# A change to a kernel

A Trainium2 kernel in raw Bass. Each change is traced through the code before it is run; then its result is given, and at the end why.

## The inputs

From the reference program:

~~~python
kernel_name = 'mk_seq_postln_d2_jaxref_r8_da7a6e'
~~~

The reference program's inputs, by name, type and shape:

~~~text
L0_attn_x: float32 [2, 2048, 128]
L0_attn_ln_g: float32 [128]
L0_attn_ln_b: float32 [128]
L0_attn_f_in_w: float32 [512, 128]
L0_attn_f_conv_w: float32 [256, 4]
L0_attn_f_conv_b: float32 [256]
L0_attn_f_xproj_w: float32 [96, 256]
L0_attn_f_dt_w: float32 [256, 64]
L0_attn_f_dt_b: float32 [256]
L0_attn_f_Alog: float32 [256, 16]
L0_attn_f_D: float32 [256]
L0_attn_f_out_w: float32 [128, 256]
L0_attn_b_in_w: float32 [512, 128]
L0_attn_b_conv_w: float32 [256, 4]
L0_attn_b_conv_b: float32 [256]
L0_attn_b_xproj_w: float32 [96, 256]
L0_attn_b_dt_w: float32 [256, 64]
L0_attn_b_dt_b: float32 [256]
L0_attn_b_Alog: float32 [256, 16]
L0_attn_b_D: float32 [256]
L0_attn_b_out_w: float32 [128, 256]
L0_ffn_router_w: float32 [128, 8]
L0_ffn_up_w: float32 [7, 128, 512]
L0_ffn_gate_w: float32 [7, 128, 512]
L0_ffn_down_w: float32 [7, 512, 128]
L0_ffn_shared_up_w: float32 [128, 512]
L0_ffn_shared_gate_w: float32 [128, 512]
L0_ffn_shared_down_w: float32 [512, 128]
L1_attn_w_qkv: float32 [128, 512]
L1_attn_b_qkv: float32 [512]
L1_attn_w_g: float32 [128, 256]
L1_attn_b_g: float32 [256]
L1_attn_w_p: float32 [256, 128]
L1_attn_b_p: float32 [128]
L1_ffn_Wr: float32 [8, 128]
L1_ffn_br: float32 [8]
L1_ffn_W1: float32 [8, 512, 128]
L1_ffn_b1: float32 [8, 512]
L1_ffn_W2: float32 [8, 128, 512]
L1_ffn_b2: float32 [8, 128]
~~~

## The kernel

This version passes the check below. Parts that the changes do not touch are left out, as marked.

~~~python
import concourse.bass as bass
from concourse import mybir
from contextlib import ExitStack
import numpy as np
F32, BF16, U32, I32 = mybir.dt.float32, mybir.dt.bfloat16, mybir.dt.uint32, mybir.dt.int32
ALU, ACT, AX = mybir.AluOpType, mybir.ActivationFunctionType, mybir.AxisListType
ds = bass.ds
P = 128
B, T, D = 2, 2048, 128
NT = B * T // P
TB = T // P
DI, NS, RK, TAPS = 256, 16, 64, 4
HALO = TAPS - 1
CH = 512
NCH = B * T // CH
HF = DI // P
FF, NE = 512, 8
FK = FF // P
ST = NT + NE - 1
NH, DK, DV = 8, 16, 32
EV = NH * DV
EPS = 1e-5
# ... lines 23 to 32 left out
FACTORS = ((0.9233720474324719, 0.5983295270873473), (-0.5618955766453696, 1.062684925042419))
# ... lines 34 to 39 left out
W_CB = W_O + HF * D
W_DB = W_CB + HF
W_D = W_DB + HF
W_A = W_D + HF
# ... lines 44 to 54 left out
def by_batch(t):
    return t.rearrange("p (b c) d -> p b c d", b=B)
def build(nc, a, out):
    pe, v, act, g, sy = nc.tensor, nc.vector, nc.scalar, nc.gpsimd, nc.sync
    with ExitStack() as ctx:
        def sem(name):
            return ctx.enter_context(nc.semaphore(name))
# ... lines 62 to 65 left out
        def sb(scope, name, shape, dt=F32):
            return scope.enter_context(nc.sbuf_tensor(unused(name), shape, dt))
# ... lines 68 to 77 left out
        bx = sb(ctx, "residual", [P, NT, D])
# ... lines 79 to 81 left out
        stats = sb(ctx, "stats", [P, NT, 6])
        moments = sb(ctx, "moments", [P, NT, 2])
# ... lines 84 to 87 left out
        ytoken = nc.dram_tensor("ytoken", ((NT + ST) * P, D), F32, kind="Internal").ap()
        s_x = [sem(f"x_in{k}") for k in range(4)]
        s_const, s_eps = sem("const_in"), sem("eps_set")
        s_stats, s_mom, s_root = sem("tile_stats"), sem("moments_made"), sem("roots_made")
        s_rstd, s_shift = sem("rstd_made"), sem("shift_made")
        s_nv, s_ns, s_ng = sem("normed_by_vector"), sem("normed_by_scalar"), sem("normed_by_gpsimd")
        count = {"stats": 0, "mom": 0, "root": 0, "rstd": 0, "shift": 0, "nv": 0, "ns": 0, "ng": 0}
        def vector_stats(tiles):
            for t in tiles:
                v.bn_stats(stats[:, t, :], bx[:, t, :]).then_inc(s_stats, 1)
            count["stats"] += len(tiles)
        def vector_moments(tiles):
            v.wait_ge(s_stats, count["stats"])
            for t in tiles:
                i = v.bn_aggr(moments[:, t, :], stats[:, t, :])
            i.then_inc(s_mom, 1)
            count["mom"] += 1
        def scalar_roots(tiles):
            t = slice(tiles[0], tiles[-1] + 1)
            act.wait_ge(s_mom, count["mom"])
            act.activation(rstd[:, t], moments[:, t, 1], ACT.Sqrt, bias=eps[:, 0:1]).then_inc(s_root, 1)
            count["root"] += 1
        def vector_rstd(tiles):
            t = slice(tiles[0], tiles[-1] + 1)
            v.wait_ge(s_root, count["root"])
            v.reciprocal(rstd[:, t], rstd[:, t]).then_inc(s_rstd, 1)
            count["rstd"] += 1
        def vector_shift(tiles):
            t = slice(tiles[0], tiles[-1] + 1)
            v.wait_ge(s_rstd, count["rstd"])
            v.scalar_tensor_tensor(shift[:, t], moments[:, t, 0], -1.0, rstd[:, t], ALU.mult, ALU.mult).then_inc(s_shift, 1)
            count["shift"] += 1
        def scalar_normed(xn, tiles):
            act.wait_ge(s_shift, count["shift"])
            for t in tiles:
                act.activation(xn[:, t, 0:D], bx[:, t, :], ACT.Identity, bias=shift[:, t:t + 1],
                               scale=rstd[:, t:t + 1]).then_inc(s_ns, 1)
            count["ns"] += len(tiles)
# ... lines 126 to 129 left out
            count["nv"] += len(tiles)
# ... lines 131 to 135 left out
            count["ng"] += len(tiles)
        def normalise_all(xn):
            every = range(NT)
            scalar_roots(every)
            vector_rstd(every)
            vector_shift(every)
            vector_normed(xn, [t for t in every if t % 8 in (0, 2, 4, 6)])
            scalar_normed(xn, [t for t in every if t % 8 in (1, 3, 5)])
            gpsimd_normed(xn, [t for t in every if t % 8 == 7])
        def layer0_mamba():
# ... lines 146 to 162 left out
            with ExitStack() as k:
# ... lines 164 to 189 left out
                def load_vector(xs):
# ... lines 191 to 193 left out
                    for q in range(4):
                        tiles = range(q * NT // 4, (q + 1) * NT // 4)
# ... lines 196 to 220 left out
                def turn_scalar(pt):
# ... lines 222 to 225 left out
                    for e, (ci, kt, u) in enumerate(turn_order()):
                        act.wait_ge(s_xturn, e + 1)
                        col = HALO + (ci * 4 + kt) * P
                        act.activation(xt[:, u, col:col + P], pt[e % 4][:, 0:P], ACT.Identity,
                                       bias=lnp[:, 1:2], scale=lnp[:, 0:1]).then_inc(s_xt, 1)
                    for i in range(2):
                        act.wait_ge(s_w[i], 48)
                        act.activation(wd[i][:, W_A:W_N], wd[i][:, W_A:W_N], ACT.Exp).then_inc(s_wexp, 1)
                        for h in range(HF):
                            act.activation(dd[i][:, h, :], ident[:, :], ACT.Identity,
                                           scale=wd[i][:, W_D + h:W_D + h + 1]).then_inc(s_diag, 1)
# ... lines 237 to 278 left out
                def tokens(m, t):
                    b, first = m // 2 // (NCH // B), m // 2 % (NCH // B) * CH
# ... lines 281 to 290 left out
                def made(by, s):
# ... lines 292 to 395 left out
                def mamba_scalar():
                    def keep_pre(k, j):
# ... lines 398 to 404 left out
                        bias = wd[m % 2][:, W_CB + j:W_CB + j + 1] if j < HF else 0.0
# ... lines 406 to 424 left out
                    def relu_abs(m, h):
                        bias = wd[m % 2][:, W_DB + h:W_DB + h + 1]
# ... lines 427 to 431 left out
                    def sigmoid(m):
                        act.wait_ge(s_ra, 2 * m + 2)
                        act.activation(ab[:, :, :], ab[:, :, :], ACT.Sigmoid, scale=-1.0,
                                       bias=keep[:, NCH + len(FACTORS):NCH + len(FACTORS) + 1]).then_inc(s_z2, 1)
                        act.wait_ge(s_z2, m + 1)
                        act.activation(ww[:, :, :], ab[:, :, :], ACT.Square).then_inc(s_zz, 1)
                    def square(m, f):
                        act.wait_ge(s_zz, m + 1)
                        for h in range(HF):
# ... lines 441 to 443 left out
                            act.activation(pa[i % SLOTS][:, :], ww[:, h, :], ACT.Square, scale=SPREAD,
                                           bias=keep[:, NCH + f:NCH + f + 1]).then_inc(s_slot, 1)
# ... lines 446 to 475 left out
                    def decays(s):
# ... lines 477 to 479 left out
                        for h in range(HF):
# ... lines 481 to 483 left out
                            act.activation(pa[i % SLOTS][:, :], dt[m % 2][:, h, :], ACT.Exp,
                                           scale=wd[m % 2][:, W_A + h * NS + n:W_A + h * NS + n + 1]).then_inc(s_slot, 1)
# ... lines 486 to 500 left out
                def mamba_vector():
# ... lines 502 to 543 left out
                    def scan(s):
# ... lines 545 to 549 left out
                        first = m // 2 % (NCH // B) == 0
# ... lines 551 to 590 left out
                def mamba_gpsimd():
                    def dt_times_u(m):
# ... lines 593 to 597 left out
                        g.tensor_tensor(dtu[m % 2][:, :, :], dt[m % 2][:, :, :], uz[m % 2][:, 0:HF, :], ALU.mult).then_inc(s_dtu, 1)
                    def inflow(s):
# ... lines 600 to 607 left out
                        g.tensor_tensor(hh[s % HHS][:, :, :], dtu[m % 2][:, :, :],
                                        bs[i // BG][:, i % BG, :].unsqueeze(1).broadcast_to([P, HF, CH]), ALU.mult).then_inc(s_gdb, 1)
                    def times_c(s):
# ... lines 611 to 616 left out
                        g.tensor_tensor(hc[s % HCS][:, :, :], hh[s % HHS][:, :, :], cs[j % 2][:, s % CG, :].unsqueeze(1).broadcast_to([P, HF, CH]),
                                        ALU.mult).then_inc(s_hc, 1)
# ... lines 619 to 626 left out
                def mamba_sync():
# ... lines 628 to 637 left out
                    def b_in(m, r):
# ... lines 639 to 641 left out
                        if m >= 1:
                            sy.wait_ge(s_gdb, made(BY_G, (m - 1) * NS + own[-1]))
# ... lines 644 to 663 left out
        s_rt, s_re = sem("router_in"), sem("experts_in")
# ... lines 665 to 667 left out
        s_back = [sem(f"back_in{i}") for i in range(4)]
# ... lines 669 to 674 left out
        s_wup, s_wgate = sem("up_weights_kept"), sem("gate_weights_kept")
        s_ht, s_yo, s_ys = sem("hidden_made"), sem("y_made"), sem("y_kept")
# ... lines 677 to 687 stand in the diff
                rc = sb(k, "rc", [P, RC_N])
                before = sb(k, "before", [P, P], BF16)
                every = sb(k, "every", [P, P], BF16)
                rw = sb(k, "rw", [P, NE])
                lg = sb(k, "lg", [P, NT, NE])
                hot = sb(k, "hot", [P, NT, NE])
                hot_b = sb(k, "hot_b", [P, NT, NE], BF16)
                work_ = sb(k, "work", [P, NT, NE])
# ... lines 696 to 702 stand in the diff
                exf = sb(k, "exf", [P, ST])
                expert = sb(k, "expert", [P, ST], I32)
                pos = sb(k, "pos", [P, NT], U32)
                token = sb(k, "token", [P, ST], U32)
# ... lines 707 to 714 left out
                if glu:
                    xall = flat(ysort[:, 0:NT, :])
# ... lines 717 to 726 left out
                def weights_sync():
                    sy.dma_start(rw[:, :], a[f"rw{layer}"]).then_inc(s_rt, 16)
                    sy.dma_start(before[:, :], a["before"]).then_inc(s_rt, 16)
                    sy.dma_start(every[:, :], a["every"]).then_inc(s_rt, 16)
                    if not glu:
# ... lines 732 to 735 left out
                    if glu:
                        sy.dma_start(ws[:, :], a["shared_w"]).then_inc(s_shared, 16)
                    sy.dma_start(wx[:, 0:4, :], a[f"l{layer}_w"][:, 0:4, :]).then_inc(s_re, 16)
                    sy.dma_start(wx[:, 4:last, :], a[f"l{layer}_w"][:, 4:last, :]).then_inc(s_re, 16)
                    load_more()
                def sorted_sync():
                    sy.wait_ge(s_scat[layer], 16 * NT)
                    for s in range(4):
                        t = slice(s * ST // 4, (s + 1) * ST // 4)
# ... lines 745 to 754 stand in the diff
                    e.wait_ge(s_ng, ng)
                x_made = (count["nv"], count["ns"], count["ng"])
                def router_tensor():
                    x_ready(pe, *x_made)
                    pe.wait_ge(s_rt, small)
                    for first in (0, 4):
                        for u in range(4):
                            gg = first + u
                            if gg >= 4:
                                pe.wait_ge(s_gxt, G4 + gg - 3)
                            for kt in range(4):
                                i = pe.transpose(p_tr[u][:, kt * P:(kt + 1) * P], x1[:, gg * 4 + kt, :], ident[:, :])
# ... lines 767 to 776 left out
                def router_scalar():
                    for first in (0, 4):
                        for u in range(4):
# ... lines 780 to 785 left out
                            act.activation(xt4[u][:, :], p_tr[u][:, :], ACT.Identity).then_inc(s_gxt, 1)
                        if glu:
                            for u in range(4):
                                act.wait_ge(s_gxt, G4 + first + u + 1)
                                act.activation(xall[:, (first + u) * 4 * P:(first + u + 1) * 4 * P], xt4[u][:, :],
                                               ACT.Identity).then_inc(s_gall, 1)
                def router_vector():
# ... lines 793 to 796 left out
                    for gg in range(8):
# ... lines 798 to 801 left out
                        else:
                            v.tensor_tensor(dst, src, brb[:, :].unsqueeze(1).broadcast_to([P, 4, NE]), ALU.add).then_inc(s_lg, 1)
# ... lines 804 to 809 left out
                def place_vector():
# ... lines 811 to 826 left out
                    v.wait_ge(s_rank, layer + 1)
# ... lines 828 to 916 left out
                def tiles_tensor():
                    def load(j):
                        regs, tiles = group(j)
# ... lines 920 to 965 left out
                def tiles_scalar():
                    def kept_up(j):
                        if j % 4 == 0:
                            regs, tiles = group(j)
# ... lines 970 to 989 left out
                    act.wait_ge(s_expert, layer + 1)
                    act.wait_ge(s_re, 32 * (layer + 1))
# ... lines 992 to 1009 left out
                def tiles_vector():
                    def load(j):
                        regs, tiles = group(j)
# ... lines 1013 to 1022 left out
                    def hidden(j):
                        if j >= 2:
                            v.wait_ge(s_yo, J0 + j - 1)
                        if glu:
                            v.wait_ge(s_sg, J0 + j + 1)
                            v.tensor_tensor(ht[j % 2][:, :], pu[j % 2][:, :], sg[j % 2][:, :], ALU.mult).then_inc(s_ht, 1)
# ... lines 1029 to 1035 left out
                    def kept_y(j):
                        if not glu:
                            v.wait_ge(s_yo, J0 + j + 1)
                            e = expert_of(j)
                            v.tensor_tensor(ysort[:, j, :], p_y[j % 2][:, 0:P], flat(b2[:, ds(e, 1), :]), ALU.add).then_inc(s_ys, 1)
                    v.wait_ge(s_expert, layer + 1)
# ... lines 1042 to 1048 left out
                    v.wait_ge(s_xsort[layer], 64)
                    v.tensor_copy(token[:, :], xsort[:, :, D]).then_inc(s_token, 1)
# ... lines 1051 to 1054 left out
                    for j in range(ST):
                        if not glu and j + 2 < ST and (j + 2) % 4 == 0:
                            load(j + 2)
                        if j + 2 < ST:
                            hidden(j + 2)
                        if glu and j + 4 < ST:
                            kept_gate(j + 4)
                        kept_y(j)
                def return_gpsimd():
                    g.wait_ge(s_token, layer + 1)
                    for j in range(ST):
                        g.wait_ge(s_ys, J0 + j + 1)
                        g.indirect_dma_start(out=ytoken, out_offset=bass.IndirectOffsetOnAxis(ap=token[:, j:j + 1], axis=0),
                                             in_=ysort[:, j, :], in_offset=None).then_inc(s_ret[layer], 16)
# ... lines 1069 to 1083 stand in the diff
                    t = slice(s * per, (s + 1) * per)
                    sy.wait_ge(s_ns, count["ns"])
                    sy.dma_start(out[:, t, :], x1[:, t, :]).then_inc(s_out, 16)
# ... lines 1087 to 1095 left out
                load_last()
                if glu:
# ... lines 1098 to 1100 left out
                more_vector()
                tiles_tensor()
                tiles_scalar()
# ... lines 1104 to 1122 stand in the diff
            s_rq, s_rk, s_qs, s_qx, s_q2, s_ks, s_k2 = (sem("q_rotated"), sem("k_rotated"), sem("q_summed"), sem("q_by_head"),
                                                        sem("q_decayed"), sem("k_summed"), sem("k_decayed"))
            s_v, s_vb, s_g, s_gt = sem("v_made"), sem("v_kept"), sem("g_made"), sem("gate_made")
            s_sc, s_dc, s_in = sem("scores_made"), sem("scores_decayed"), sem("outputs_made")
            s_k2T, s_k2t, s_kv, s_acc, s_mask = (sem("k_turned"), sem("k_kept"), sem("kv_made"), sem("kv_summed"), sem("state_made"))
# ... lines 1128 to 1136 stand in the diff
                mean4 = sb(k, "mean4", [P, 4])
                block = sb(k, "block", [P, EV])
# ... lines 1139 to 1149 left out
                gt = two("gt", [P, 2, B * C])
                sm = [sb(k, f"sm{r}", [P, B, 2, C]) for r in range(4)]
# ... lines 1152 to 1163 stand in the diff
                        sy.dma_start(dst, a[src]).then_inc(s_small, 16)
                def retention_tensor():
                    def turn_x(c):
                        if c >= 1:
# ... lines 1168 to 1173 stand in the diff
                    def project_q(c):
                        pe.wait_ge(s_xtr, c + 1)
                        if c >= 1:
                            pe.wait_ge(s_gt, c)
                        for r in range(2):
                            i = pe.matmul(p_q[:, r * B * C:(r + 1) * B * C], wqk[:, r * D:(r + 1) * D], xt_[c % 2][:, :], start=True, stop=True)
                        i.then_inc(s_q, 1)
                    def project_k(c):
# ... lines 1182 to 1185 left out
                        for r in range(2):
                            i = pe.matmul(p_k[:, r * B * C:(r + 1) * B * C], wqk[:, (2 + r) * D:(3 + r) * D], xt_[c % 2][:, :],
# ... lines 1188 to 1213 left out
                    def outputs(c, j):
                        if j == 0:
                            pe.wait_ge(s_q2, c + 1)
                            pe.wait_ge(s_mask, c) if c >= 1 else pe.wait_ge(s_state0, 1)
# ... lines 1218 to 1228 left out
                    def turn_k(c):
                        pe.wait_ge(s_k2, c + 1)
                        pe.wait_ge(s_xtr, min(c + 2, TB))
# ... lines 1232 to 1242 left out
                    def variance(c):
                        pe.wait_ge(s_og2, c + 1)
                        pe.wait_ge(s_acc, c + 1)
                        for j in range(2):
                            for b in range(B):
                                at = 4 * (j * B + b)
                                i = pe.matmul(p_kv[:, at:at + 4], og2[:, j, b, :], mean4[:, :], start=True, stop=True)
                        i.then_inc(s_var, 1)
                    def widen(c):
                        pe.wait_ge(s_root, c + 1)
                        for at in range(2 * B):
                            i = pe.matmul(p_kv[:, at * C:(at + 1) * C], flat(rw[:, at * 4:(at + 1) * 4, :]), ident[:, :],
                                          start=True, stop=True)
                        i.then_inc(s_wide, 1)
                    def project_out(c):
                        pe.wait_ge(s_gy, c + 1)
                        pe.wait_ge(s_rk, min(c + 3, TB))
                        for b in range(B):
# ... lines 1261 to 1268 stand in the diff
                    project_k(0)
                    turn_x(1)
                    pe.wait_ge(s_centre, 6)
# ... lines 1272 to 1274 left out
                    for c in range(TB):
# ... lines 1276 to 1278 left out
                        if c + 1 < TB:
# ... lines 1280 to 1299 left out
                def retention_scalar():
                    def kept_x(c):
# ... lines 1302 to 1304 left out
                        act.activation(xt_[c % 2][:, :], p_turn[:, 0:B * P], ACT.Identity).then_inc(s_xtr, 1)
                    def kept_k(c):
# ... lines 1307 to 1309 left out
                        act.activation(k2t[c % 2][:, :, :], view(p_turn, B, P, 256), ACT.Identity).then_inc(s_k2t, 1)
                    def squares(c):
                        act.wait_ge(s_in, 2 * c + 2)
                        if c >= 1:
# ... lines 1314 to 1323 stand in the diff
                            act.wait_ge(s_t1, c - 1)
# ... lines 1325 to 1344 stand in the diff
                        if c >= 1:
                            v.wait_ge(s_summed, c)
                        for r, part in enumerate((ra[j], rb[j])):
                            i = v.scalar_tensor_tensor(part[:, :, :], view(bnk, B, C, r * B * C), bqk[:, 2 * j + r:2 * j + r + 1],
                                                       over_b(rot[:, 2 * j + r, c * C:(c + 1) * C]), ALU.add, ALU.mult)
# ... lines 1350 to 1354 left out
                    def kept_v(c):
# ... lines 1356 to 1359 left out
                        v.tensor_tensor(vb[c % 2][:, :, :], view(p_v, B, EV), bv[:, :].unsqueeze(1).broadcast_to([P, B, EV]),
                                        ALU.add).then_inc(s_vb, 1)
                    def decayed(c, s):
                        for u in range(2):
# ... lines 1364 to 1367 left out
                            v.tensor_tensor(sm[r][:, :, :, :].rearrange("p b m c -> p b (m c)"), view(p_s[u], B, 2 * C),
                                            flat(decay[:, 2 * r:2 * r + 2, :]).unsqueeze(1).broadcast_to([P, B, 2 * C]),
                                            ALU.mult).then_inc(s_dc, 1)
                    def summed(c):
# ... lines 1372 to 1374 left out
                        v.scalar_tensor_tensor(acc[:, :, :], acc[:, :, :], gam[:, 0:1], view(p_kv, B, EV), ALU.mult, ALU.add).then_inc(s_acc, 1)
                    def gated(c):
                        v.wait_ge(s_og2, c + 1)
# ... lines 1378 to 1389 stand in the diff
                        if c >= 1:
                            v.wait_ge(s_po, c)
# ... lines 1392 to 1405 stand in the diff
                    rotate_k(0)
                    kept_v(0)
                    v.wait_ge(s_small, 96)
                    for c in range(TB):
# ... lines 1410 to 1432 stand in the diff
                        if c >= 2:
                            g.wait_ge(s_sc, 4 * (c - 1))
                            g.wait_ge(s_in, 2 * (c - 1))
                        g.tensor_tensor(qr[c % 2][:, :, :], ra[0][:, :, :], rb[0][:, :, :], ALU.add).then_inc(s_qs, 1)
                        g.wait_ge(s_qs, c + 1)
                        g.tensor_tensor(qx[c % 2][:, :, :, :], qr[c % 2][:, :, :].unsqueeze(2).broadcast_to([P, B, 2, C]),
                                        heads2[:, :].unsqueeze(1).unsqueeze(3).broadcast_to([P, B, 2, C]), ALU.mult).then_inc(s_qx, 1)
# ... lines 1440 to 1442 left out
                        g.tensor_tensor(kr[c % 2][:, :, :], ra[1][:, :, :], rb[1][:, :, :], ALU.add).then_inc(s_ks, 1)
                        g.tensor_tensor(q2[c % 2][:, :, :], qr[c % 2][:, :, :], over_b(edge[:, 0, :]), ALU.mult).then_inc(s_q2, 1)
                        g.wait_ge(s_ks, c + 1)
                        g.tensor_tensor(k2[c % 2][:, :, :], kr[c % 2][:, :, :], over_b(edge[:, 1, :]), ALU.mult).then_inc(s_k2, 1)
                    def masked(c):
                        g.wait_ge(s_acc, c + 1)
# ... lines 1449 to 1469 stand in the diff
                retention_vector()
                retention_gpsimd()
# ... lines 1472 to 1474 left out
        with ExitStack() as k:
            xn = sb(k, "xn", [P, NT, D + 1])
# ... lines 1477 to 1482 stand in the diff
                shapes = {"wqk": [P, 4 * D], "wv": [P, EV], "wg": [P, EV], "wp": [P, 2, D], "bqk": [P, 4], "bv": [P, EV], "bg": [P, 2],
                          "bp": [P, D]}
                held = [sb(k_rot, n, shape) for n, shape in shapes.items()]
                def tables_sync():
                    for (n, shape), t in zip(shapes.items(), held):
                        dst = t[:, :, :] if len(shape) == 3 else t[:, :]
                        sy.dma_start(dst, a[n].partition_broadcast(P) if n in ("bv", "bp") else a[n]).then_inc(s_tab, 16)
                def rotations_sync():
                    for r in range(4):
                        sy.wait_ge(s_ys, 8 * r + 1)
                        sy.dma_start(rot[:, r, :], a["rot"][:, r, :]).then_inc(s_rot, 16)
                means = [sb(k_rot, f"head_mean{u}", [P, NH]) for u in range(2)]
                def centre_vector():
                    v.wait_ge(s_tab, 128)
                    by_head = [t[:, :].rearrange("p (h d) -> p h d", h=NH) for t in (held[1], held[5])]
                    for t, m in zip(by_head, means):
                        v.tensor_reduce(m[:, :], t, AX.X, ALU.add).then_inc(s_centre, 1)
                    v.wait_ge(s_centre, 2)
                    for m in means:
                        v.tensor_scalar(m[:, :], m[:, :], 1.0 / DV, None, ALU.mult).then_inc(s_centre, 1)
# ... lines 1503 to 1512 stand in the diff
    k["keep"] = np.broadcast_to(keep, (P, len(keep)))
    k["number"] = (np.arange(NT)[None, :] * P + np.arange(P)[:, None]).astype(np.float32)
    k["pads"] = np.zeros((ST * P, D + 1), np.float32)
    k["pads"][:, D] = NT * P + np.arange(ST * P)
# ... lines 1517 to 1521 left out
    row = np.concatenate([NE - np.arange(NE), run.reshape(-1), P * np.arange(NT), np.ones(NE), np.arange(ST + 3)])
    f32 = np.float32
    pos = np.arange(T, dtype=f32)
    scale = ((np.arange(0, D, 2, dtype=f32) + f32(0.4 * D)) / f32(1.4 * D))[:, None] ** (pos[None, :] / f32(512.0))
    angle = (f32(1.0) / f32(10000.0) ** (np.arange(D // 2, dtype=f32) / f32(D // 2)))[:, None] * pos[None, :]
# ... lines 1527 to 1589 left out
~~~

## The check

Each version is built for the chip and then run in the instruction-level simulator with its race detector on. The run must end, and the outputs must be finite and agree with the reference within bounds. A version can fail by a data race, a semaphore race, a deadlock, NaN or inf, wrong values, a read of memory that it has not written, or a refusal by the build. The simulator fills memory that was never written with NaN and refuses most reads of bytes that still belong to an earlier tile. The race detector takes semaphore waits and drains, with what follows from them, as order. Queue order serves between TensorE's matmuls and transposes, except in the row-tile case below; on another engine it does not order a compute instruction's write after an earlier compute instruction's read, whatever the distance. It also counts as data races, when nothing orders them, two engines on one PSUM bank and 32-partition quadrant, reads included; two matmuls from different row tiles of one tiling mode into one bank and quadrant; and two Pool instructions in which different Q7 cores both read or both write the same 16 partitions, the cores being counted from each operand's start partition. A wait on an engine's compute instruction covers its earlier compute instructions. Most reads of SBUF or PSUM bytes last written under another tensor's name are refused, padding included.

## Change 1, to the kernel above

~~~diff
--- before.py
+++ after.py
@@ -677,11 +677,10 @@
         s_zero, s_bxq = sem("pad_zeroed"), sem("expert_added")
         s_out = sem("out_stored")
         routed = {"route": 0, "zero": 0, "bxq": 0, "back": 0}
-        def experts(glu, layer, xn, load_more, load_last, more_vector):
+        def experts(glu, layer, xn, ysort, factor2, load_more, load_last, more_vector):
             with ExitStack() as k:
                 q = (2 if glu else 1) * FF
                 xsort = sb(k, "xsort", [P, ST, D + 1])
-                ysort = sb(k, "ysort", [P, ST, D])
                 back = ysort[:, 0:NT, :]
                 wx = sb(k, "wx", [P, NE, q + FF])
                 x1 = xn[:, :, 0:D]
@@ -696,7 +695,6 @@
                 incl = sb(k, "incl", [P, NE, NT])
                 tot = sb(k, "tot", [P, NE, NT])
                 top = sb(k, "top", [P, NT])
-                factor2 = sb(k, "factor2", [P, NT])
                 tiles_of = sb(k, "tiles_of", [P, NE])
                 ends = sb(k, "ends", [P, NE])
                 cmp_ = sb(k, "cmp", [P, ST, NE])
@@ -745,10 +743,11 @@
                         sy.dma_start(xsort[:, t, :], xsorted[layer].rearrange("(t p) d -> p t d", p=P)[:, t, :]).then_inc(s_xsort[layer], 16)
                 per = NT // 4
                 def back_sync():
+                    tokens = ytoken.rearrange("(t p) d -> p t d", p=P)
                     sy.wait_ge(s_ret[layer], 16 * ST)
                     for s in range(4):
-                        sy.dma_start(back[:, s * per:(s + 1) * per, :],
-                                     ytoken.rearrange("(t p) d -> p t d", p=P)[:, s * per:(s + 1) * per, :]).then_inc(s_back[s], 16)
+                        for first, n in [(b * TB + 4 * s, 4) for b in range(B)] if glu else [(s * per, per)]:
+                            sy.dma_start(back[:, first:first + n, :], tokens[:, first:first + n, :]).then_inc(s_back[s], 16)
                 def x_ready(e, nv, ns, ng):
                     e.wait_ge(s_nv, nv)
                     e.wait_ge(s_ns, ns)
@@ -1069,15 +1068,9 @@
                 def added_vector(s):
                     mine = range(s * per, (s + 1) * per)
                     t = slice(s * per, (s + 1) * per)
-                    v.wait_ge(s_back[s], 16 * (layer + 1))
-                    if glu:
-                        for one in mine:
-                            i = v.scalar_tensor_tensor(bx[:, one, :], back[:, one, :], factor2[:, one:one + 1], bx[:, one, :],
-                                                       ALU.mult, ALU.add)
-                    else:
-                        i = v.tensor_tensor(bx[:, t, :], x1[:, t, :], back[:, t, :], ALU.add)
-                    i.then_inc(s_bxq, 1)
-                    v.wait_ge(s_bxq, layer * 4 + s + 1)
+                    v.wait_ge(s_back[s], 16 * B + 16)
+                    v.tensor_tensor(bx[:, t, :], x1[:, t, :], back[:, t, :], ALU.add).then_inc(s_bxq, 1)
+                    v.wait_ge(s_bxq, s + 1)
                     vector_stats(mine)
                     vector_moments(mine)
                 def out_sync(s):
@@ -1104,19 +1097,18 @@
                 tiles_vector()
                 return_gpsimd()
                 back_sync()
-                for s in range(4):
-                    mine = range(s * per, (s + 1) * per)
-                    added_vector(s)
-                    scalar_roots(mine)
-                    vector_rstd(mine)
-                    vector_shift(mine)
-                    scalar_normed(xn, mine)
-                    if not glu:
+                if not glu:
+                    for s in range(4):
+                        mine = range(s * per, (s + 1) * per)
+                        added_vector(s)
+                        scalar_roots(mine)
+                        vector_rstd(mine)
+                        vector_shift(mine)
+                        scalar_normed(xn, mine)
                         out_sync(s)
-                if not glu:
                     sy.wait_ge(s_out, 64)
                 phase_end()
-        def layer1_retention(rot, held, s_tab, s_rot, s_centre, xn):
+        def layer1_retention(rot, held, s_tab, s_rot, s_centre, xn, back, factor2):
             x1 = xn[:, :, 0:D]
             s_small, s_state0, s_bp = sem("retention_in"), sem("state_zeroed"), sem("bias_added")
             s_xT, s_xtr, s_q, s_k = sem("x_c_turned"), sem("x_c_kept"), sem("q_made"), sem("k_made")
@@ -1128,9 +1120,14 @@
             s_og2, s_var, s_root, s_rs, s_wide = (sem("squares_made"), sem("variance_made"), sem("spread_root"), sem("spread_step"),
                                                   sem("spread_wide"))
             s_t1, s_gy, s_po, s_res = sem("gated_out"), sem("gated_y"), sem("out_made"), sem("res_added")
+            s_iadd, s_ist, s_imo, s_ost, s_omo = (sem("experts_added"), sem("in_stats"), sem("in_moments"), sem("out_stats"),
+                                                  sem("out_moments"))
+            s_inv, s_inv0, s_ish0, s_lr0, s_lr, s_ish, s_xin, s_xout, s_xlast = (sem("spread_plus_eps"), sem("first_spread"), sem("first_eps"), sem("first_roots"),
+                                                                sem("norm_roots"), sem("in_shift"), sem("x_normed"), sem("out_normed"), sem("last_normed"))
             with ExitStack() as k:
                 wqk, wv, wg, wp, bqk, bv, bg, bp = held
                 C = P
+                FIRST = 4
                 decay = sb(k, "decay", [P, NH, C])
                 edge = sb(k, "edge", [P, 2, C])
                 heads2 = sb(k, "heads2", [P, 2])
@@ -1152,12 +1149,25 @@
                 og2 = sb(k, "og2", [P, 2, B, C])
                 t1 = sb(k, "t1", [P, 2 * B * C])
                 gy = sb(k, "gy", [P, 2, B, C])
-                rs = sb(k, "rs", [P, B * NH])
+                rs = sb(k, "rs", [P, B * NH + 2 * B])
+                lr = [sb(k, f"lr{u}", [P, 2 * B]) for u in range(2)]
+                ish = [sb(k, f"ish{u}", [P, B]) for u in range(2)]
+                lr0 = sb(k, "lr0", [P, B, FIRST])
+                ish0 = sb(k, "ish0", [P, B, FIRST])
                 rw = sb(k, "rw", [P, B * NH, DV])
                 p_turn, p_q, p_k, p_v, p_s0, p_s1, p_out, p_kv = [bank(k, f"pr{u}") for u in range(8)]
                 p_s = (p_s0, p_s1)
                 over_b = lambda t: t.unsqueeze(1).broadcast_to([P, B, C])
-                x_made = (count["nv"], count["ns"], count["ng"])
+                means = moments[:, :, 0].rearrange("p (b c) -> p b c", b=B)
+                variances = moments[:, :, 1].rearrange("p (b c) -> p b c", b=B)
+                def tiles_of(c):
+                    return [b * TB + c for b in range(B)]
+                def ahead(c):
+                    return c + 3 if 1 <= c < TB - 3 else TB - 2 if c == TB else None
+                def behind(c):
+                    return c - 3 if 3 <= c <= TB else TB - 1 if c == TB + 1 else None
+                def spreads(c):
+                    return sum((1 <= t <= TB) + (ahead(t) is not None) + (behind(t) is not None) for t in range(c + 1))
                 def retention_sync():
                     for dst, src in ((edge[:, :, :], "edge"), (heads2[:, :], "heads2"), (mean4[:, :], "mean4"), (block[:, :], "block"),
                                      (gam[:, :], "gam"), (decay[:, :, :], "decay")):
@@ -1168,6 +1178,7 @@
                             pe.wait_ge(s_xtr, c)
                         if c >= 2:
                             pe.wait_ge(s_k2t, c - 1)
+                        pe.wait_ge(s_xin, c + 1)
                         for b in range(B):
                             i = pe.transpose(p_turn[:, b * P:(b + 1) * P], x1[:, b * TB + c, :], ident[:, :])
                         i.then_inc(s_xT, 1)
@@ -1261,8 +1272,6 @@
                             for j in range(2):
                                 i = pe.matmul(p_k[:, b * P:(b + 1) * P], gy[:, j, b, :], wp[:, j, :], start=j == 0, stop=j == 1)
                         i.then_inc(s_po, 1)
-                    pe.wait_ge(s_nv, x_made[0])
-                    pe.wait_ge(s_ns, x_made[1])
                     pe.wait_ge(s_tab, 128)
                     turn_x(0)
                     project_q(0)
@@ -1314,10 +1323,25 @@
                             act.wait_ge(s_var, c)
                         act.activation(og2[:, :, :, :].rearrange("p j b c -> p (j b c)"), p_out[:, :], ACT.Square).then_inc(s_og2, 1)
                     def root(c):
-                        act.wait_ge(s_rs, 2 * c + 2)
+                        act.wait_ge(s_rs, c + 2)
                         if c >= 1:
                             act.wait_ge(s_wide, c)
-                        act.activation(rw[:, :, :], rs[:, :].unsqueeze(2).broadcast_to([P, B * NH, DV]), ACT.Sqrt).then_inc(s_root, 1)
+                        act.activation(rw[:, :, :], rs[:, 0:B * NH].unsqueeze(2).broadcast_to([P, B * NH, DV]), ACT.Sqrt).then_inc(s_root, 1)
+                    def norm_roots(c):
+                        act.wait_ge(s_rs, c + 1)
+                        if c >= 5:
+                            act.wait_ge(s_xout, c - 4)
+                        act.activation(lr[c % 2][:, :], rs[:, B * NH:], ACT.Sqrt).then_inc(s_lr, 1)
+                    def normed_in(c):
+                        if c < FIRST:
+                            act.wait_ge(s_ish, 1)
+                            scale, shift_ = lr0[:, :, c], ish0[:, :, c]
+                        else:
+                            act.wait_ge(s_ish, c - 2)
+                            scale, shift_ = lr[(c - 3) % 2][:, 0:B], ish[(c - 3) % 2][:, :]
+                        for b, t in enumerate(tiles_of(c)):
+                            i = act.activation(xn[:, t, 0:D], bx[:, t, :], ACT.Identity, bias=shift_[:, b:b + 1], scale=scale[:, b:b + 1])
+                        i.then_inc(s_xin, 1)
                     def gates(c):
                         act.wait_ge(s_g, c + 1)
                         if c >= 2:
@@ -1325,20 +1349,31 @@
                         for j in range(2):
                             i = act.activation(gt[c % 2][:, j, :], p_q[:, j * B * C:(j + 1) * B * C], ACT.Silu, bias=bg[:, j:j + 1])
                         i.then_inc(s_gt, 1)
+                    act.wait_ge(s_inv0, 2)
+                    act.activation(lr0[:, :, :], lr0[:, :, :], ACT.Sqrt).then_inc(s_lr0, 1)
+                    normed_in(0)
+                    normed_in(1)
                     kept_x(0)
+                    normed_in(2)
+                    normed_in(3)
                     kept_x(1)
                     gates(0)
                     for c in range(TB):
                         if c >= 1:
                             squares(c - 1)
                             root(c - 1)
+                        norm_roots(c)
                         kept_k(c)
+                        if 1 <= c < TB - 3:
+                            normed_in(c + 3)
                         if c + 2 < TB:
                             kept_x(c + 2)
                         if c + 1 < TB:
                             gates(c + 1)
                     squares(TB - 1)
                     root(TB - 1)
+                    norm_roots(TB)
+                    norm_roots(TB + 1)
                 def retention_vector():
                     def rotate(c, j, bnk, s_made, s_summed, s_turned):
                         v.wait_ge(s_made, c + 1)
@@ -1378,12 +1413,52 @@
                         v.wait_ge(s_gt, c + 1)
                         v.tensor_tensor(t1[:, :], p_out[:, :], flat(gt[c % 2][:, :, :]), ALU.mult).then_inc(s_t1, 1)
                     def inverse(c):
-                        v.wait_ge(s_var, c + 1)
-                        if c >= 1:
-                            v.wait_ge(s_root, c)
-                        v.tensor_scalar(rs[:, :], p_kv[:, 0:B * NH], EPS, None, ALU.add).then_inc(s_rs, 1)
-                        v.wait_ge(s_rs, 2 * c + 1)
+                        if c >= 1:
+                            v.wait_ge(s_lr, c)
+                        for chunk, s_made, at in ((ahead(c), s_imo, 0), (behind(c), s_omo, B)):
+                            if chunk is not None:
+                                if at == 0 and c < TB:
+                                    v.wait_ge(s_imo, chunk - FIRST + 1)
+                                else:
+                                    v.wait_ge(s_omo, chunk + 1)
+                                v.tensor_scalar(rs[:, B * NH + at:B * NH + at + B], variances[:, :, chunk], EPS, None, ALU.add).then_inc(s_inv, 1)
+                        if 1 <= c <= TB:
+                            v.wait_ge(s_var, c)
+                            v.tensor_scalar(rs[:, 0:B * NH], p_kv[:, 0:B * NH], EPS, None, ALU.add).then_inc(s_inv, 1)
+                        if spreads(c):
+                            v.wait_ge(s_inv, spreads(c))
                         v.reciprocal(rs[:, :], rs[:, :]).then_inc(s_rs, 1)
+                    def in_shift(c):
+                        v.wait_ge(s_lr, c + 1)
+                        if c >= 3:
+                            v.wait_ge(s_xin, c + 2)
+                        v.scalar_tensor_tensor(ish[c % 2][:, :], means[:, :, ahead(c)], -1.0, lr[c % 2][:, 0:B], ALU.mult, ALU.mult).then_inc(s_ish, 1)
+                    def experts_in(chunks):
+                        tiles = [t for c in chunks for t in tiles_of(c)]
+                        v.wait_ge(s_back[chunks[-1] // 4], 16 * B)
+                        for t in tiles:
+                            i = v.scalar_tensor_tensor(bx[:, t, :], back[:, t, :], factor2[:, t:t + 1], bx[:, t, :], ALU.mult, ALU.add)
+                        i.then_inc(s_iadd, 1)
+                        made = max(chunks[-1] - FIRST + 2, 1)
+                        v.wait_ge(s_iadd, made)
+                        for t in tiles:
+                            i = v.bn_stats(stats[:, t, :], bx[:, t, :])
+                        i.then_inc(s_ist, 1)
+                        v.wait_ge(s_ist, made)
+                        for t in tiles:
+                            i = v.bn_aggr(moments[:, t, :], stats[:, t, :])
+                        i.then_inc(s_imo if chunks[0] >= FIRST else s_inv0, 1)
+                    def out_moments(c):
+                        v.wait_ge(s_ost, c + 1)
+                        for t in tiles_of(c):
+                            i = v.bn_aggr(moments[:, t, :], stats[:, t, :])
+                        i.then_inc(s_omo, 1)
+                    def normed_last(c, turn_, at):
+                        v.wait_ge(s_lr, turn_ + 1)
+                        for b, t in enumerate(tiles_of(c)):
+                            i = v.tensor_scalar(xn[:, t, 0:D], bx[:, t, :], moments[:, t, 0:1], lr[turn_ % 2][:, at + b:at + b + 1],
+                                                ALU.subtract, ALU.mult)
+                        i.then_inc(s_xlast, 1)
                     def normed(c):
                         v.wait_ge(s_wide, c + 1)
                         v.wait_ge(s_t1, c + 1)
@@ -1392,14 +1467,24 @@
                         v.tensor_tensor(gy[:, :, :, :].rearrange("p j b c -> p (j b c)"), p_kv[:, :], t1[:, :], ALU.mult).then_inc(s_gy, 1)
                     def added(c):
                         v.wait_ge(s_po, c + 1)
-                        if c % 4 == 0:
-                            v.wait_ge(s_bp, c // 4 + 1)
+                        v.wait_ge(s_bp, c + 1)
                         res = by_batch(bx[:, :, :])[:, :, c:c + 1, :]
                         v.tensor_tensor(res, res, view(p_k, B, P).unsqueeze(2), ALU.add).then_inc(s_res, 1)
                         v.wait_ge(s_res, c + 1)
-                        vector_stats([b * TB + c for b in range(B)])
+                        for t in tiles_of(c):
+                            i = v.bn_stats(stats[:, t, :], bx[:, t, :])
+                        i.then_inc(s_ost, 1)
+                    experts_in(range(FIRST))
+                    v.wait_ge(s_inv0, 1)
+                    v.tensor_scalar(lr0[:, :, :], variances[:, :, 0:FIRST], EPS, None, ALU.add).then_inc(s_ish0, 1)
+                    v.wait_ge(s_ish0, 1)
+                    v.reciprocal(lr0[:, :, :], lr0[:, :, :]).then_inc(s_inv0, 1)
+                    v.memset(rs[:, :], 1.0)
                     v.memset(acc[:, :, :], 0.0)
                     v.memset(state[:, :, :], 0.0).then_inc(s_state0, 1)
+                    v.wait_ge(s_lr0, 1)
+                    v.scalar_tensor_tensor(ish0[:, :, :], means[:, :, 0:FIRST], -1.0, lr0[:, :, :], ALU.mult, ALU.mult).then_inc(s_ish, 1)
+                    v.wait_ge(s_state0, 1)
                     v.wait_ge(s_tab, 128)
                     v.wait_ge(s_rot, 64)
                     rotate_q(0)
@@ -1410,23 +1495,33 @@
                         decayed(c, 0)
                         if c >= 1:
                             gated(c - 1)
-                            inverse(c - 1)
+                        inverse(c)
                         if c + 1 < TB:
                             rotate_q(c + 1)
                             rotate_k(c + 1)
+                        if 1 <= c < TB - 3:
+                            in_shift(c)
                         decayed(c, 1)
                         if c >= 1:
                             normed(c - 1)
                         if c + 1 < TB:
                             kept_v(c + 1)
+                        if c + FIRST < TB:
+                            experts_in([c + FIRST])
+                        if c >= 2:
+                            out_moments(c - 2)
                         summed(c)
                         if c >= 1:
                             added(c - 1)
                     gated(TB - 1)
-                    inverse(TB - 1)
+                    out_moments(TB - 2)
+                    inverse(TB)
+                    normed_last(TB - 2, TB, 0)
                     normed(TB - 1)
                     added(TB - 1)
-                    vector_moments(range(NT))
+                    out_moments(TB - 1)
+                    inverse(TB + 1)
+                    normed_last(TB - 1, TB + 1, B)
                 def retention_gpsimd():
                     def rotate(c):
                         g.wait_ge(s_rq, c + 1)
@@ -1449,21 +1544,30 @@
                         g.wait_ge(s_in, 2 * c + 2)
                         g.tensor_tensor(state[:, :, :], acc[:, :, :], block[:, :].unsqueeze(1).broadcast_to([P, B, EV]),
                                         ALU.mult).then_inc(s_mask, 1)
-                    def with_bias(s):
-                        mine = slice(4 * s, 4 * s + 4)
-                        g.tensor_tensor(by_batch(bx[:, :, :])[:, :, mine, :], by_batch(x1)[:, :, mine, :],
-                                        bp[:, :].unsqueeze(1).unsqueeze(1).broadcast_to([P, B, 4, D]), ALU.add).then_inc(s_bp, 1)
-                    g.wait_ge(s_nv, x_made[0])
-                    g.wait_ge(s_ns, x_made[1])
+                    def with_bias(c, n=1):
+                        g.wait_ge(s_xin, c + n)
+                        g.tensor_tensor(by_batch(bx[:, :, :])[:, :, c:c + n, :], by_batch(x1)[:, :, c:c + n, :],
+                                        bp[:, :].unsqueeze(1).unsqueeze(1).broadcast_to([P, B, n, D]), ALU.add).then_inc(s_bp, n)
+                    def normed_out(c):
+                        g.wait_ge(s_lr, c + 4)
+                        for b, t in enumerate(tiles_of(c)):
+                            i = g.tensor_scalar(xn[:, t, 0:D], bx[:, t, :], moments[:, t, 0:1], lr[(c + 3) % 2][:, B + b:B + b + 1],
+                                                ALU.subtract, ALU.mult)
+                        i.then_inc(s_xout, 1)
                     g.wait_ge(s_tab, 128)
                     g.wait_ge(s_small, 96)
                     rotate(0)
+                    with_bias(0, FIRST)
                     for c in range(TB):
-                        if c % 4 == 0:
-                            with_bias(c // 4)
                         if c + 1 < TB:
                             rotate(c + 1)
+                        if c >= 3:
+                            normed_out(c - 3)
+                        if 1 <= c < TB - 3:
+                            with_bias(c + 3)
+                        if c + 1 < TB:
                             masked(c)
+                    normed_out(TB - 3)
                 retention_sync()
                 retention_tensor()
                 retention_scalar()
@@ -1477,6 +1581,8 @@
             v.tensor_copy(xn[:, :, D], number[:, :]).then_inc(s_nv, 1)
             count["nv"] += 1
             normalise_all(xn)
+            ysort = sb(k, "ysort", [P, ST, D])
+            factor2 = sb(k, "factor2", [P, NT])
             with ExitStack() as k_rot:
                 rot = sb(k_rot, "rot", [P, 4, T])
                 s_tab, s_rot, s_centre = sem("tables_in"), sem("rotations_in"), sem("values_centred")
@@ -1503,10 +1609,9 @@
                     v.wait_ge(s_centre, 4)
                     for t, m in zip(by_head, means):
                         v.tensor_tensor(t, t, m[:, :].unsqueeze(2).broadcast_to([P, NH, DV]), ALU.subtract).then_inc(s_centre, 1)
-                experts(True, 0, xn, tables_sync, rotations_sync, centre_vector)
-                layer1_retention(rot, held, s_tab, s_rot, s_centre, xn)
-            normalise_all(xn)
-            experts(False, 1, xn, lambda: None, lambda: None, lambda: None)
+                experts(True, 0, xn, ysort, factor2, tables_sync, rotations_sync, centre_vector)
+                layer1_retention(rot, held, s_tab, s_rot, s_centre, xn, ysort[:, 0:NT, :], factor2)
+            experts(False, 1, xn, ysort, factor2, lambda: None, lambda: None, lambda: None)
 def constants():
     k = {"ident": np.eye(P, dtype=np.float32)}
     keep = np.array([c % (NCH // B) > 0 for c in range(NCH)] + [f[0] for f in FACTORS] + [-LN2], np.float32)
~~~

### Trace

1. The hunks in order.
   - `experts` takes `ysort` and `factor2` as arguments; their inner allocations go.
   - `back_sync` splits the glu copy into B DMAs per `s_back[s]`.
   - `added_vector` now serves only layer 1, with new `s_back` and `s_bxq` values. The post-expert normalisation of layer 0 leaves `experts`.
   - Retention gains 14 semaphores and `lr`, `ish`, `lr0`, `ish0`; `rs` grows to 20 columns. PE `turn_x` waits `s_xin`, and the old x waits go.
   - ACT gains `norm_roots` and `normed_in`. Vector gets a new `inverse`, plus `in_shift`, `experts_in`, `out_moments` and `normed_last`. Pool gets a per-chunk `with_bias` and `normed_out`.
   - The second `normalise_all` goes.

2. Does `s_back` add up? Under glu, each s gives chunks 4s..4s+3 of both batches, `(b*TB+4*s, 4)`, two DMAs, 32. `experts_in` waits `s_back[chunks[-1] // 4]` for `16*B` = 32, a full count. Layer 1 adds 16, and `16 * B + 16` = 48 is its wait. `s_bxq` is untouched in layer 0, so `s + 1` fits.

3. Lifetimes. The back DMAs may still be in flight when layer 0 ends, but their target `ysort` now lives in the outer scope, and SP has waited `s_ret`. `ysort` takes 39·128·4 = 19968 bytes. In layer 0 the sum only moves outward; in retention it is new, but wx (49152 bytes) and xsort are gone by then. Space is no concern. `factor2` keeps its name from writer to reader.

4. Start of retention. `experts_in(range(4))`: `made` = max(3-4+2, 1) = 1, and `s_inv0` becomes 1. Vector waits 1, adds EPS (`s_ish0` 1, waited), and the reciprocal takes `s_inv0` to 2. ACT waits 2, takes Sqrt in place and increments `s_lr0`. Vector waits it, writes `ish0`, and `s_ish` is 1. `normed_in(0..3)` wait `s_ish` 1, which also covers ACT's own read of `lr0`. Later chunk c has `made` = c-2: 2 for chunk 4, 13 for chunk 15, matching the increments.

5. `inverse(0)`: both chunks are None and `spreads(0)` is 0, so the reciprocal reads `rs` with no wait of its own. Is the memset of `rs` ordered? A trailing increment on the `state` memset and `v.wait_ge(s_state0, 1)` cover it. All 20 columns hold 1.0, so stale columns only alternate between reciprocals and stay positive.

6. `s_inv` counts. c=1: ahead 4 and variance 0, total 2. c=2: total 4. c=3: behind 0 joins, total 7. c=13: ahead is None. c=16: ahead gives 14, behind 13, variance 15. c=17: behind 15 only. `spreads` uses the same predicates. `s_imo` for ahead(c)=c+3 needs c, supplied by `experts_in([c+3])` in trip c-1. `s_omo` for behind c-3 needs c-2, from `out_moments(c-3)` in trip c-1. At 16, `s_omo` 15 comes from the `out_moments(TB-2)` just before; at 17, 16 likewise.

7. Is `rs` overwritten while ACT reads it? `root(c-1)` waits `s_rs` c+1, then `norm_roots(c)` follows. `inverse(c)` waits `s_lr` c, which is `norm_roots(c-1)`, queued after `root(c-2)`. A wait on an ACT instruction covers earlier ones, so both readers are done. `inverse(17)` waits 17, after `root(15)`.

8. `lr[c%2]` is rewritten by `norm_roots(c)`. Its readers from turn c-2:
   - Pool `normed_out(c-5)`, closed by `s_xout` c-4.
   - Vector `in_shift(c-2)`, before `inverse(c)` and so under `s_rs` c+1.
   - ACT's own `normed_in(c+1)`. ACT queue order does not order a write after a read, but `s_rs` c+1 follows `inverse(c)`, which waited `s_lr` c, and `norm_roots(c-1)` comes after that read.

   For c=16, `normed_out(11)` gives `s_xout` 12; for c=17, `normed_out(12)` gives 13.

9. `ish[c%2]`: `in_shift(c)` waits `s_xin` c+2, i.e. `normed_in(c+1)`, the previous reader. `normed_in(c+3)` waits `s_ish` c+1, and `in_shift(c)` makes it c+1. At c=12, chunk 15 waits 13.

10. `bx` and `xn`. `with_bias` waits `s_xin` before replacing `bx`; `added(c)` waits `s_bp` c+1 (4 at once for the first chunks, then one each). Could `normed_out(c)` overwrite `x1` still read by `with_bias` on the same Pool queue? It waits `s_lr` c+4, behind `inverse(c+3)`, `s_omo`, `s_ost`, and `added(c)` with its `s_bp` wait; that closes it. PE's `turn_x(c)` read ended before the kept x that feeds the same chain. `moments` and `stats` rewrites follow the same chain through `s_ish` and `s_imo`.

11. `then_inc(s_bp, n)` with n=4 on a Pool instruction: the Trainium skill's Key Constraints list gives compute semaphores a step of 1. Whether the builder refuses 4 is not visible; no printed line shows such a check, and only this one instruction does it.

12. A deadlock? Trip 1: vector runs `inverse(1)` (needs `s_var` 1, `s_lr` 1), rotates 2, then `in_shift(1)` needs `norm_roots(1)`, which needs `s_rs` 2, already made. ACT then does `kept_k(1)` and `normed_in(4)`; Pool's `with_bias(4)` follows, then `masked(1)`. `turn_x(3)` needs `s_xin` 4, made before the loop. Trip 5: `norm_roots(5)` needs `normed_out(0)`, in Pool trip 3 with `s_lr` 4. Last: `normed_out(13)` needs `s_lr` 17 from `norm_roots(16)`, needing `s_xout` 12. Every arrow points backwards. The inner PE loop is partly left out, but its order is not changed.

13. Coverage of `xn` for layer 1: `normed_out` does 0..13, `normed_last(14)` uses `lr[0]` columns 0:2, `normed_last(15)` `lr[1]` columns 2:4, as `inverse` laid them. Column D is untouched. `s_xlast` has no waiter, so layer 1 rests on the barrier between phases. The body of `phase_end` and the lines after `retention_gpsimd()` are left out.

14. Operands: the Pool `tensor_scalar` takes SBUF fp32 operands and two fp32 [P,1] scalars, with no PSUM. The views are [P,B] or [P,B,4] on both sides.

15. Nothing found fails. The riskiest access is the reuse of `lr` by three engines, closed by `act.wait_ge(s_xout, c - 4)` and `v.wait_ge(s_lr, c)`. The remaining doubts are the increment of 4 and the unseen phase barrier. The forecast is a pass.

Verdict before the run: it passes the check (chance of passing: 80 in 100).

### Result

The version passed the check. It also gave the right result on a Trainium2 chip.

## Why change 1 passed

A near version failed with a data race:

~~~text
RaceCondition: Single-core race (core 0)
WRITE(lr1) without proper synchronization with prior op READ(lr1) which is Pool instruction #597, but this WRITE is only synchronized with Pool instructions through #596.
Prior Instruction I-15366 :  PL TensorScalarPtr wait:S[norm_roots]>=16 out=[dt.float32@xn_set+1548:[[4128, 128], [1, 128]]] in=[dt.float32@residual_set+1536:[[4096, 128], [1, 128]], dt.float32@moments_set+24:[[64, 128], [1, 1]], dt.float32@lr1_set+2:[[4, 128], [1, 1]]] op0=AluOpType.subtract reverse0=False op1=AluOpType.mult reverse1=False apply_transpose=False is_tensor_scalar_addr=False is_scalar_tensor_tensor=False is_tensor_tensor_scan=False negate_second_output=False 
[cut]
~~~

From that version to this one:

~~~diff
--- before.py
+++ after.py
@@ -1123,6 +1123,6 @@
             s_iadd, s_ist, s_imo, s_ost, s_omo = (sem("experts_added"), sem("in_stats"), sem("in_moments"), sem("out_stats"),
                                                   sem("out_moments"))
-            s_inv, s_inv0, s_ish0, s_lr0, s_lr, s_ish, s_xin, s_xout = (sem("spread_plus_eps"), sem("first_spread"), sem("first_eps"), sem("first_roots"),
-                                                                sem("norm_roots"), sem("in_shift"), sem("x_normed"), sem("out_normed"))
+            s_inv, s_inv0, s_ish0, s_lr0, s_lr, s_ish, s_xin, s_xout, s_xlast = (sem("spread_plus_eps"), sem("first_spread"), sem("first_eps"), sem("first_roots"),
+                                                                sem("norm_roots"), sem("in_shift"), sem("x_normed"), sem("out_normed"), sem("last_normed"))
             with ExitStack() as k:
                 wqk, wv, wg, wp, bqk, bv, bg, bp = held
@@ -1459,5 +1459,5 @@
                             i = v.tensor_scalar(xn[:, t, 0:D], bx[:, t, :], moments[:, t, 0:1], lr[turn_ % 2][:, at + b:at + b + 1],
                                                 ALU.subtract, ALU.mult)
-                        i.then_inc(s_xout, 1)
+                        i.then_inc(s_xlast, 1)
                     def normed(c):
                         v.wait_ge(s_wide, c + 1)
~~~

The easiest place to break is the two-slot `lr`, rewritten by ACT in `norm_roots(c)` while Pool's `normed_out(c-5)` may still read it. The line `act.wait_ge(s_xout, c - 4)` guards it, and it holds only if every count of `s_xout` that can fill it comes from Pool. At c = 17 it asks for 13, the increment of `normed_out(12)`.

The near version had `normed_last` increment `s_xout` too. `normed_last(TB - 2, TB, 0)` runs on Vector after `norm_roots(16)`, which needs only `s_xout` 12. Twelve Pool increments plus that Vector one make 13, so `norm_roots(17)` could write `lr[1]` while chunk 12 was being read. The message fits: the Pool read waits `norm_roots>=16` (c + 4 with c = 12), its output offset 1548 is 12·129, it reads `lr1`, and ACT was ordered only through Pool #596, not #597. The writing instruction is cut from the message; `norm_roots(17)` is the likely one.

With `i.then_inc(s_xlast, 1)` in `normed_last`, `s_xout` again counts Pool's chunks alone. The rule, from the code's counting and the message, is that a counted wait proves one engine's progress only when the other engines' increments cannot fill it.

The trace in hindsight. The forecast was right. Step 8 decided it: it listed the readers of `lr[c%2]` and computed that at c = 17 "`normed_out(12)` gives 13". It did not say that Pool is the only engine that increments `s_xout`, the fact the near version lacked; step 13 noted `s_xlast` but not why it is separate.

The open doubt of step 11 is settled for this kernel: the Pool increment of 4 built, passed the simulator, and the chip run was right, although the Trainium skill's Key Constraints list gives compute semaphores a step of 1. Step 13's phase barrier rested on left-out lines; the pass shows no fault there, but not which line gives the order. Step 12 also relied on a partly left-out PE loop.

To carry over. When a counted semaphore guards reuse of a small buffer, list every instruction on every engine that increments it, and check at the last trips that another engine's increment cannot stand in for the awaited reader's.
